# A change to a kernel

A Trainium2 kernel in Tile for eight cores. Each change is traced through the code before it is run; then its result is given, and at the end why.

## The inputs

From the reference program:

~~~python
kernel_name = 'mk_adj_preln_d1_adj_r2_b8da49'
_drawn_inputs = setup_float32
def setup_float32(seed: int=0):
    np.random.seed(seed)
    _w = jnp.asarray
    def _rec_inputs():
        import jax
        import jax.numpy as jnp
        _gk = jax.random.key(0)
        x = 7.22e-05 + 1 * jax.random.normal(jax.random.fold_in(_gk, 1), (32, 256, 1024), jnp.float32)
        _w = (1.0 + jnp.arange(256, dtype=jnp.float32)) ** (-0.5)
        _w = _w / _w.mean()
        _pij = jnp.clip(0.0078125 * _w[:, None] * _w[None, :], 0.0, 1.0)
        _a = jax.random.uniform(jax.random.fold_in(_gk, 2), (256, 256)) < _pij
        _a = jnp.logical_or(_a, jnp.swapaxes(_a, -1, -2))
        _a = jnp.logical_or(_a, jnp.eye(256, dtype=bool))
        _af = _a.astype(jnp.float32)
        _af = _af * jax.random.uniform(jax.random.fold_in(_gk, 3), (256, 256), jnp.float32, 0.05, 0.0885215)
        adj = _af
        return (x, adj)
    x, adj = _rec_inputs()
    def _L0_gnn_setup():
        import jax, jax.numpy as jnp
        import numpy as np
        B, S, N = (8, 256, 1024)
        HID = 256
        K = 8
        def _construct_adj(x, k):
            Bn, Sn, Nn = x.shape
            fv = x.mean(axis=1)
            nf = fv / jnp.linalg.norm(fv, axis=1, keepdims=True)
            sim = nf[:, :, None] * nf[:, None, :]
            kk = min(k, Nn - 1)
            _, idx = jax.lax.top_k(sim, kk + 1)
            idx = idx[..., 1:]
            b_ix = jnp.arange(Bn)[:, None, None]
            r_ix = jnp.arange(Nn)[None, :, None]
            adj = jnp.zeros((Bn, Nn, Nn), x.dtype).at[b_ix, r_ix, idx].set(1.0)
            adj = jnp.maximum(adj, jnp.swapaxes(adj, 1, 2))
            d = jnp.arange(Nn)
            adj = adj.at[:, d, d].set(1.0)
            return adj
        def _gc(x, adj, W, b):
            deg = adj.sum(axis=2, keepdims=True)
            deg = jnp.where(deg == 0, jnp.ones_like(deg), deg)
            h = x @ W.T + b
            return jnp.einsum('bij,bjh->bih', adj / deg, h)
        key = jax.random.key(0)
        k0, k1, k2 = jax.random.split(key, 3)
        x = jax.random.normal(k0, (B, S, N), jnp.float32)
        W1 = jax.random.normal(k1, (HID, S), jnp.float32) * 0.02
        b1 = jnp.zeros((HID,), jnp.float32)
        W2 = jax.random.normal(k2, (S, HID), jnp.float32) * 0.02
        b2 = jnp.zeros((S,), jnp.float32)
        return {'x': x, 'W1': W1, 'b1': b1, 'W2': W2, 'b2': b2}
    _L0_gnn_all = _L0_gnn_setup()
    _L0_gnn_in = {k: v for k, v in _L0_gnn_all.items() if k in ('b1', 'b2')}
    del _L0_gnn_all
    return {'x': x, 'adj': adj, 'L0_gnn_b1': _L0_gnn_in['b1'], 'L0_gnn_b2': _L0_gnn_in['b2']}
def setup_float32(seed=0):
    import zlib
    import numpy as np
    out = dict(_drawn_inputs(seed))
    spreads = {'L0_gnn_b1': (0.0, 0.555), 'L0_gnn_b2': (0.0, 0.1)}
    factors = {}
    for name, (base, spread) in spreads.items():
        noise = np.random.default_rng([zlib.crc32(name.encode()), seed]).standard_normal(out[name].shape)
        drawn = base * np.exp(spread * noise) if base else spread * noise
        out[name] = jnp.asarray(drawn.astype(out[name].dtype))
    for name, factor in factors.items():
        out[name] = (out[name] * factor).astype(out[name].dtype)
    return out
def setup_inputs():
    return {k: jnp.asarray(v).astype(jnp.bfloat16) for k, v in setup_float32(0).items()}
~~~

## The kernel

This version passes the check below.

~~~python
from concourse import mybir
from concourse.masks import make_identity
from concourse.replica_groups import (
    CoreAddress,
    get_dma_mask_from_physical,
    logical_to_physical_core_id,
)
ACT = mybir.ActivationFunctionType
OP = mybir.AluOpType
BF = mybir.dt.bfloat16
F32 = mybir.dt.float32
NB = 4
EPS = 1e-5
BIG = 1.0e30
LOWEST = -3.0e38
def input_shard_spec():
    return {"x": (("core_a", "core_b", "hbm"), None, None)}
def kernel(tc, ins, outs):
    nc = tc.nc
    x, adj, b1, b2 = ins["x"], ins["adj"], ins["L0_gnn_b1"], ins["L0_gnn_b2"]
    out = outs[0]
    v, s, g, t = nc.vector, nc.scalar, nc.gpsimd, nc.tensor
    with (
        tc.sbuf_pool(name="const", bufs=1) as cp,
        tc.sbuf_pool(name="big", bufs=1) as bp,
        tc.sbuf_pool(name="work", bufs=2) as wp,
        tc.psum_pool(name="mm", bufs=5) as mm,
        tc.psum_pool(name="sm", bufs=1) as sm,
    ):
        xs = [bp.tile([128, 2, 1024], BF, name=f"x{b}") for b in range(NB)]
        os_ = [bp.tile([128, 2, 1024], BF, name=f"o{b}") for b in range(NB)]
        recv = [bp.tile([128, 7, 2, 1024], BF, name=f"rv{b}") for b in range(NB)]
        def load_x(b):
            for st in range(2):
                nc.sync.dma_start(out=xs[b][:, st, :], in_=x[b, st * 128 : (st + 1) * 128, :])
        load_x(0)
        w = cp.tile([128, 2, 256], BF, name="w")
        nc.scalar.dma_start(out=w[:], in_=adj.rearrange("(a p) n -> p a n", p=128))
        bb = cp.tile([128, 2, 2], BF, name="bb")
        nc.scalar.dma_start(out=bb[:, 0, :], in_=b1.rearrange("(a p) -> p a", p=128))
        nc.scalar.dma_start(out=bb[:, 1, :], in_=b2.rearrange("(a p) -> p a", p=128))
        for b in range(1, NB):
            load_x(b)
        ident = cp.tile([128, 128], BF, name="ident")
        make_identity(nc, ident[:])
        delta = cp.tile([8, 8], F32, name="delta")
        g.tensor_copy(out=delta[:], in_=ident[0:8, 0:8])
        half = cp.tile([8, 128], F32, name="half")
        g.memset(half[:], 0.5)
        sel = cp.tile([8, 8, 128], BF, name="sel")
        g.tensor_scalar(
            out=sel[:],
            in0=ident[0:8, 0:8].unsqueeze(2).to_broadcast([8, 8, 128]),
            scalar1=-BIG,
            scalar2=None,
            op0=OP.mult,
        )
        eps = cp.tile([128, 1], F32, name="eps")
        g.memset(eps[:], EPS)
        zeros = cp.tile([128, 512], BF, name="zeros")
        g.memset(zeros[:], 0.0)
        bias = cp.tile([128, 2, 2], F32, name="bias")
        v.tensor_copy(out=bias[:], in_=bb[:])
        wt = cp.tile([128, 2, 256], BF, name="wt")
        ws = cp.tile([128, 2, 256], BF, name="ws")
        for a in range(2):
            for c in range(2):
                tp = sm.tile([128, 128], BF, name="tp", tag="misc")
                t.transpose(tp[:], w[:, a, c * 128 : (c + 1) * 128], ident[:])
                v.tensor_copy(out=wt[:, c, a * 128 : (a + 1) * 128], in_=tp[:])
        v.tensor_scalar(out=ws[:], in0=wt[:], scalar1=1.0 / 9.0, scalar2=None, op0=OP.mult)
        rz = [cp.tile([128, 2, 64], BF, name=f"rz{i}") for i in range(2)]
        mt2 = [cp.tile([128, 8, 2], BF, name=f"mt{i}") for i in range(2)]
        for i in range(2):
            g.memset(rz[i][:], 0.0)
            g.memset(mt2[i][:], 1.0)
        def compute(b):
            xb, ob = xs[b], os_[b]
            rzb, mt = rz[b % 2], mt2[b % 2]
            st6 = wp.tile([128, 2, 2, 6], F32, name="st6")
            mv = wp.tile([128, 2, 2], F32, name="mv")
            for st in range(2):
                for h in range(2):
                    v.bn_stats(out=st6[:, st, h, :], in_=xb[:, st, h * 512 : (h + 1) * 512])
                v.bn_aggr(out=mv[:, st, :], in_=st6[:, st, :, :])
            u = wp.tile([128, 2, 1024], BF, name="u")
            for st in range(2):
                v.tensor_scalar(
                    out=u[:, st, :], in0=xb[:, st, :], scalar1=mv[:, st, 0:1], scalar2=mv[:, st, 0:1],
                    op0=OP.max, op1=OP.subtract,
                )
            sd = wp.tile([128, 2], F32, name="sd")
            s.activation(out=sd[:], in_=mv[:, :, 1], func=ACT.Sqrt, bias=eps[:], scale=1.0)
            r = wp.tile([128, 2], F32, name="r")
            v.reciprocal(out=r[:], in_=sd[:])
            v.tensor_copy(
                out=rzb[:, :, 0:64:9], in_=r[:].unsqueeze(2).to_broadcast([128, 2, 8])
            )
            wr = wp.tile([128, 2, 256], BF, name="wr")
            for st in range(2):
                v.tensor_scalar(
                    out=wr[:, st, :], in0=wt[:, st, :], scalar1=r[:, st : st + 1], scalar2=1.0 / 9.0,
                    op0=OP.mult, op1=OP.mult,
                )
            f8 = sm.tile([8, 128], F32, name="f8", tag="f8")
            for st in range(2):
                for q in range(8):
                    t.matmul(
                        f8[:], rzb[:, st, q * 8 : q * 8 + 8], u[:, st, q * 128 : (q + 1) * 128],
                        start=(st == 0 and q == 0), stop=(st == 1 and q == 7),
                    )
            misc = sm.tile([128, 512], F32, name="misc", tag="misc")
            ft = misc[:, 0:8]
            p1s = wp.tile([128, 8, 256], BF, name="p1s")
            for qq in range(4):
                pt = mm.tile([128, 2, 256], F32, name="pt", tag="mm")
                for i in range(2):
                    q = qq * 2 + i
                    for st in range(2):
                        t.matmul(
                            pt[:, i, :], u[:, st, q * 128 : (q + 1) * 128], wr[:, st, :],
                            start=(st == 0), stop=(st == 1),
                        )
                    for st in range(2):
                        t.matmul(
                            ft[:, q : q + 1], u[:, st, q * 128 : (q + 1) * 128], rzb[:, st, 0:1],
                            start=(st == 0), stop=(st == 1),
                        )
                s.activation(out=p1s[:, qq * 2 : qq * 2 + 2, :], in_=pt[:], func=ACT.Copy)
            p1 = {}
            for h in range(2):
                for kt in range(2):
                    p = mm.tile([128, 512], F32, name="p1", tag="mm")
                    p1[kt, h] = p
                    for st in range(2):
                        t.matmul(
                            p[:], wr[:, st, kt * 128 : (kt + 1) * 128], u[:, st, h * 512 : (h + 1) * 512],
                            start=(st == 0), stop=False, skip_group_check=True,
                        )
            c16 = wp.tile([8, 16], F32, name="c16")
            f8b = wp.tile([8, 128], F32, name="f8b")
            v.max(out=c16[:, 0:8], in_=f8[:])
            v.match_replace(out=f8b[:], in_to_replace=c16[:, 0:8], in_values=f8[:], imm_value=LOWEST)
            v.max(out=c16[:, 8:16], in_=f8b[:])
            dd = wp.tile([8, 8, 10], F32, name="dd")
            v.tensor_tensor(
                out=dd[:], in0=c16[:, 0:10].unsqueeze(1).to_broadcast([8, 8, 10]),
                in1=delta[:].unsqueeze(2).to_broadcast([8, 8, 10]), op=OP.mult,
            )
            rr = sm.tile([128, 80], F32, name="rr", tag="rr")
            t.matmul(rr[:], half[:], dd[:].rearrange("p a b -> p (a b)"), start=True, stop=True)
            v16 = wp.tile([128, 16], F32, name="v16")
            rb = wp.tile([128, 80], F32, name="rb")
            v.max(out=v16[:, 0:8], in_=rr[:])
            v.match_replace(out=rb[:], in_to_replace=v16[:, 0:8], in_values=rr[:], imm_value=LOWEST)
            v.max(out=v16[:, 8:16], in_=rb[:])
            thr = wp.tile([128, 2], F32, name="thr")
            v.tensor_tensor(out=thr[:], in0=v16[:, 0:16:8], in1=v16[:, 1:16:8], op=OP.add)
            gt = wp.tile([128, 8], F32, name="gt")
            v.tensor_scalar(out=gt[:], in0=ft, scalar1=thr[:, 0:1], scalar2=None, op0=OP.is_lt)
            v.scalar_tensor_tensor(
                out=mt[:, :, 0], in0=ft, scalar=thr[:, 1:2], in1=gt[:], op0=OP.is_gt, op1=OP.mult
            )
            g8 = wp.tile([8, 128], F32, name="g8")
            m8 = wp.tile([8, 128], BF, name="m8")
            v.tensor_scalar(out=g8[:], in0=f8[:], scalar1=thr[0:8, 0:1], scalar2=None, op0=OP.is_lt)
            v.scalar_tensor_tensor(
                out=m8[:], in0=f8[:], scalar=thr[0:8, 1:2], in1=g8[:], op0=OP.is_gt, op1=OP.mult
            )
            mbd = wp.tile([8, 8, 128], BF, name="mbd")
            g.tensor_tensor(
                out=mbd[:], in0=m8[:].unsqueeze(1).to_broadcast([8, 8, 128]),
                in1=ident[0:8, 0:8].unsqueeze(2).to_broadcast([8, 8, 128]), op=OP.mult,
            )
            for h in range(2):
                for kt in range(2):
                    for q in range(4):
                        t.matmul(
                            p1[kt, h][:, q * 128 : (q + 1) * 128], sel[:, h * 4 + q, :], m8[:],
                            start=False, stop=(q == 3), skip_group_check=True,
                        )
            ss = sm.tile([128, 2, 2], F32, name="ss", tag="rr")
            for kt in range(2):
                for q in range(8):
                    t.matmul(
                        ss[:, kt, :], p1s[:, q, kt * 128 : (kt + 1) * 128], mt[:, q, :],
                        start=(q == 0), stop=(q == 7),
                    )
            d1 = wp.tile([128, 2], F32, name="d1")
            v.tensor_tensor(out=d1[:], in0=ss[:, :, 0], in1=bias[:, 0, :], op=OP.add)
            ht = wp.tile([128, 2], F32, name="ht")
            v.scalar_tensor_tensor(
                out=ht[:], in0=ss[:, :, 1], scalar=9.0 / 1024.0, in1=bias[:, 0, :], op0=OP.mult, op1=OP.add
            )
            h8 = wp.tile([128, 2], BF, name="h8")
            v.tensor_scalar(out=h8[:], in0=ht[:], scalar1=0.0, scalar2=8.0, op0=OP.max, op1=OP.mult)
            wv = wp.tile([128, 2], F32, name="wv")
            v.tensor_scalar(
                out=wv[:], in0=h8[:], scalar1=9.0 / 1024.0 - 1.0, scalar2=None, op0=OP.mult
            )
            e1p = misc[:, 16:18]
            for so in range(2):
                for kt in range(2):
                    t.matmul(
                        e1p[:, so : so + 1], ws[:, kt, so * 128 : (so + 1) * 128], h8[:, kt : kt + 1],
                        start=(kt == 0), stop=(kt == 1),
                    )
            e1 = wp.tile([128, 2], F32, name="e1")
            v.tensor_tensor(out=e1[:], in0=e1p, in1=bias[:, 1, :], op=OP.add)
            h1 = wp.tile([128, 2, 1024], BF, name="h1")
            sums = wp.tile([128, 2, 2], F32, name="sums")
            for h in range(2):
                s.activation(
                    out=h1[:, 0, h * 512 : (h + 1) * 512], in_=p1[0, h][:], func=ACT.Relu,
                    bias=d1[:, 0:1], accum_out=sums[:, 0, h : h + 1],
                )
                v.scalar_tensor_tensor(
                    out=h1[:, 1, h * 512 : (h + 1) * 512], in0=p1[1, h][:], scalar=d1[:, 1:2], in1=zeros[:],
                    op0=OP.add, op1=OP.max, accum_out=sums[:, 1, h : h + 1],
                )
            ts_ = wp.tile([128, 2], F32, name="ts")
            v.tensor_tensor(out=ts_[:], in0=sums[:, :, 0], in1=sums[:, :, 1], op=OP.add)
            v2 = wp.tile([128, 2, 8], BF, name="v2")
            v.scalar_tensor_tensor(
                out=v2[:], in0=ts_[:].unsqueeze(2).to_broadcast([128, 2, 8]), scalar=9.0 / 1024.0,
                in1=wv[:].unsqueeze(2).to_broadcast([128, 2, 8]), op0=OP.mult, op1=OP.add,
            )
            qp = misc[0:8, 256:512]
            for kt in range(2):
                t.matmul(qp, v2[:, kt, :], ws[:, kt, :], start=(kt == 0), stop=(kt == 1))
            qs = wp.tile([8, 256], BF, name="qs")
            s.activation(out=qs[:], in_=qp, func=ACT.Copy)
            for so in range(2):
                for h in range(2):
                    p2 = mm.tile([128, 512], F32, name="p2", tag="mm")
                    hs = slice(h * 512, (h + 1) * 512)
                    for kt in range(2):
                        t.matmul(
                            p2[:], ws[:, kt, so * 128 : (so + 1) * 128], h1[:, kt, hs],
                            start=(kt == 0), stop=False,
                        )
                    if h == 0:
                        t.matmul(p2[:], ident[:], xb[:, so, hs], start=False, stop=False)
                    t.matmul(
                        p2[:], qs[:, so * 128 : (so + 1) * 128], mbd[:, h * 4 : h * 4 + 4, :].rearrange("p a b -> p (a b)"),
                        start=False, stop=True,
                    )
                    if h == 0:
                        s.activation(
                            out=ob[:, so, hs], in_=p2[:], func=ACT.Identity, bias=e1[:, so : so + 1]
                        )
                    else:
                        v.scalar_tensor_tensor(
                            out=ob[:, so, hs], in0=p2[:], scalar=e1[:, so : so + 1], in1=xb[:, so, hs],
                            op0=OP.add, op1=OP.add,
                        )
        for b in range(NB):
            compute(b)
        with tc.collective(
            replica_groups=[list(range(8))], shared_outs=[rv[:] for rv in recv], sems=7 * NB
        ) as cc:
            for arm in tc.SwitchCoreId([mybir.EngineType.Pool, mybir.EngineType.SP], n=128):
                me = arm.logical % 8
                base = arm.logical - me
                phys = [logical_to_physical_core_id(base + q, arm.node_id_4) for q in range(8)]
                if me == 0:
                    cc.wait_entry_barrier(synchronizes=[])
                    masks = [get_dma_mask_from_physical(phys[q], phys[0]) for q in range(8)]
                    for b in range(NB):
                        for so in range(2):
                            nc.sync.dma_start(
                                out=out[b, so * 128 : (so + 1) * 128, :], in_=os_[b][:, so, :]
                            )
                        for q in range(1, 8):
                            cc.wait_inc(
                                cc.sems[b * 7 + q - 1], 2 * masks[q].bit_count(),
                                acquire=[recv[b][:, q - 1]],
                            )
                            nc.sync.dma_start(
                                out=out[q * NB + b].rearrange("(a p) n -> p a n", p=128),
                                in_=recv[b][:, q - 1],
                            )
                else:
                    dst = CoreAddress.from_physical(phys[0])
                    mask = get_dma_mask_from_physical(phys[me], phys[0])
                    for b in range(NB):
                        for so in range(2):
                            cc.remote_dma(
                                recv[b][:, me - 1, so, :], os_[b][:, so, :],
                                remote_sem=cc.sems[b * 7 + me - 1],
                                pid=dst.pnc, routing_id=dst.rid, dma_engine_mask=mask,
                            )
~~~

## The check

Each version is built for the chip and then run in the instruction-level simulator with its race detector on. The run must end, and the outputs must be finite and agree with the reference within bounds. A version can fail by a data race, a semaphore race, a deadlock, NaN or inf, wrong values, a read of memory that it has not written, or a refusal by the build. The simulator fills memory that was never written with NaN and refuses most reads of bytes that still belong to an earlier tile. Tile gives a tile its slot at its first write; tiles of one tag take their slots in the order in which the code first writes them, while other ready work may be reordered; a deadlock over slots is found when the kernel is built.

## Change 1, to the kernel above

~~~diff
--- before.py
+++ after.py
@@ -13,6 +13,7 @@
 EPS = 1e-5
 BIG = 1.0e30
 LOWEST = -3.0e38
+N_WARM = 12
 def input_shard_spec():
     return {"x": (("core_a", "core_b", "hbm"), None, None)}
 def kernel(tc, ins, outs):
@@ -24,249 +25,300 @@
         tc.sbuf_pool(name="const", bufs=1) as cp,
         tc.sbuf_pool(name="big", bufs=1) as bp,
         tc.sbuf_pool(name="work", bufs=2) as wp,
-        tc.psum_pool(name="mm", bufs=5) as mm,
+        tc.psum_pool(name="pp", bufs=4) as pp,
+        tc.psum_pool(name="pq", bufs=2) as pq,
         tc.psum_pool(name="sm", bufs=1) as sm,
     ):
         xs = [bp.tile([128, 2, 1024], BF, name=f"x{b}") for b in range(NB)]
         os_ = [bp.tile([128, 2, 1024], BF, name=f"o{b}") for b in range(NB)]
         recv = [bp.tile([128, 7, 2, 1024], BF, name=f"rv{b}") for b in range(NB)]
-        def load_x(b):
-            for st in range(2):
-                nc.sync.dma_start(out=xs[b][:, st, :], in_=x[b, st * 128 : (st + 1) * 128, :])
-        load_x(0)
         w = cp.tile([128, 2, 256], BF, name="w")
-        nc.scalar.dma_start(out=w[:], in_=adj.rearrange("(a p) n -> p a n", p=128))
         bb = cp.tile([128, 2, 2], BF, name="bb")
-        nc.scalar.dma_start(out=bb[:, 0, :], in_=b1.rearrange("(a p) -> p a", p=128))
-        nc.scalar.dma_start(out=bb[:, 1, :], in_=b2.rearrange("(a p) -> p a", p=128))
-        for b in range(1, NB):
-            load_x(b)
         ident = cp.tile([128, 128], BF, name="ident")
-        make_identity(nc, ident[:])
         delta = cp.tile([8, 8], F32, name="delta")
-        g.tensor_copy(out=delta[:], in_=ident[0:8, 0:8])
         half = cp.tile([8, 128], F32, name="half")
-        g.memset(half[:], 0.5)
         sel = cp.tile([8, 8, 128], BF, name="sel")
-        g.tensor_scalar(
-            out=sel[:],
-            in0=ident[0:8, 0:8].unsqueeze(2).to_broadcast([8, 8, 128]),
-            scalar1=-BIG,
-            scalar2=None,
-            op0=OP.mult,
-        )
         eps = cp.tile([128, 1], F32, name="eps")
-        g.memset(eps[:], EPS)
+        tiny = cp.tile([128, 1], F32, name="tiny")
         zeros = cp.tile([128, 512], BF, name="zeros")
-        g.memset(zeros[:], 0.0)
         bias = cp.tile([128, 2, 2], F32, name="bias")
-        v.tensor_copy(out=bias[:], in_=bb[:])
         wt = cp.tile([128, 2, 256], BF, name="wt")
         ws = cp.tile([128, 2, 256], BF, name="ws")
-        for a in range(2):
-            for c in range(2):
-                tp = sm.tile([128, 128], BF, name="tp", tag="misc")
-                t.transpose(tp[:], w[:, a, c * 128 : (c + 1) * 128], ident[:])
-                v.tensor_copy(out=wt[:, c, a * 128 : (a + 1) * 128], in_=tp[:])
-        v.tensor_scalar(out=ws[:], in0=wt[:], scalar1=1.0 / 9.0, scalar2=None, op0=OP.mult)
         rz = [cp.tile([128, 2, 64], BF, name=f"rz{i}") for i in range(2)]
         mt2 = [cp.tile([128, 8, 2], BF, name=f"mt{i}") for i in range(2)]
-        for i in range(2):
-            g.memset(rz[i][:], 0.0)
-            g.memset(mt2[i][:], 1.0)
-        def compute(b):
-            xb, ob = xs[b], os_[b]
-            rzb, mt = rz[b % 2], mt2[b % 2]
-            st6 = wp.tile([128, 2, 2, 6], F32, name="st6")
-            mv = wp.tile([128, 2, 2], F32, name="mv")
+        with (
+            tc.manual_schedule(),
+            tc.collective(
+                replica_groups=[list(range(8))], shared_outs=[rv[:] for rv in recv], sems=7 * NB
+            ) as cc,
+        ):
             for st in range(2):
+                nc.sync.dma_start(out=xs[0][:, st, 0:512], in_=x[0, st * 128 : (st + 1) * 128, 0:512])
+                s.dma_start(out=xs[0][:, st, 512:1024], in_=x[0, st * 128 : (st + 1) * 128, 512:1024])
+            nc.sync.dma_start(out=w[:], in_=adj.rearrange("(a p) n -> p a n", p=128))
+            for b in range(1, NB):
+                nc.sync.dma_start(out=xs[b][:], in_=x[b].rearrange("(a p) n -> p a n", p=128))
+            v.memset(eps[:], EPS)
+            s.activation(out=tiny[:], in_=eps[:], func=ACT.Sqrt)
+            s.dma_start(out=bb[:, 0, :], in_=b1.rearrange("(a p) -> p a", p=128))
+            s.dma_start(out=bb[:, 1, :], in_=b2.rearrange("(a p) -> p a", p=128))
+            v.memset(zeros[:], 0.0)
+            for i in range(2):
+                v.memset(rz[i][:], 0.0)
+                v.memset(mt2[i][:], 1.0)
+            v.memset(half[:], 0.5)
+            make_identity(nc, ident[:])
+            g.tensor_copy(out=delta[:], in_=ident[0:8, 0:8])
+            g.tensor_scalar(
+                out=sel[:],
+                in0=ident[0:8, 0:8].unsqueeze(2).to_broadcast([8, 8, 128]),
+                scalar1=-BIG, scalar2=None, op0=OP.mult,
+            )
+            for _ in range(N_WARM):
+                wm = pq.tile([128, 512], F32, name="wm", tag="pq")
+                t.matmul(wm[:], zeros[:, 0:128], zeros[:], start=True, stop=True)
+            wtp = sm.tile([128, 2, 256], BF, name="wtp", tag="misc")
+            st6s, mvs = {}, {}
+            def bn(b, st, h):
+                if (b, 0) not in st6s:
+                    st6s[b, 0] = wp.tile([128, 2, 2, 6], F32, name="st6")
+                    mvs[b] = wp.tile([128, 2, 2], F32, name="mv")
+                v.bn_stats(out=st6s[b, 0][:, st, h, :], in_=xs[b][:, st, h * 512 : (h + 1) * 512])
+                st6s.setdefault(b, set()).add((st, h))
+            def bn_missing(b, st):
+                done = st6s.get(b, set())
                 for h in range(2):
-                    v.bn_stats(out=st6[:, st, h, :], in_=xb[:, st, h * 512 : (h + 1) * 512])
-                v.bn_aggr(out=mv[:, st, :], in_=st6[:, st, :, :])
-            u = wp.tile([128, 2, 1024], BF, name="u")
-            for st in range(2):
-                v.tensor_scalar(
-                    out=u[:, st, :], in0=xb[:, st, :], scalar1=mv[:, st, 0:1], scalar2=mv[:, st, 0:1],
-                    op0=OP.max, op1=OP.subtract,
-                )
-            sd = wp.tile([128, 2], F32, name="sd")
-            s.activation(out=sd[:], in_=mv[:, :, 1], func=ACT.Sqrt, bias=eps[:], scale=1.0)
-            r = wp.tile([128, 2], F32, name="r")
-            v.reciprocal(out=r[:], in_=sd[:])
-            v.tensor_copy(
-                out=rzb[:, :, 0:64:9], in_=r[:].unsqueeze(2).to_broadcast([128, 2, 8])
-            )
-            wr = wp.tile([128, 2, 256], BF, name="wr")
-            for st in range(2):
-                v.tensor_scalar(
-                    out=wr[:, st, :], in0=wt[:, st, :], scalar1=r[:, st : st + 1], scalar2=1.0 / 9.0,
-                    op0=OP.mult, op1=OP.mult,
-                )
-            f8 = sm.tile([8, 128], F32, name="f8", tag="f8")
-            for st in range(2):
-                for q in range(8):
-                    t.matmul(
-                        f8[:], rzb[:, st, q * 8 : q * 8 + 8], u[:, st, q * 128 : (q + 1) * 128],
-                        start=(st == 0 and q == 0), stop=(st == 1 and q == 7),
-                    )
-            misc = sm.tile([128, 512], F32, name="misc", tag="misc")
-            ft = misc[:, 0:8]
-            p1s = wp.tile([128, 8, 256], BF, name="p1s")
-            for qq in range(4):
-                pt = mm.tile([128, 2, 256], F32, name="pt", tag="mm")
-                for i in range(2):
-                    q = qq * 2 + i
-                    for st in range(2):
+                    if (st, h) not in done:
+                        bn(b, st, h)
+            def compute(b):
+                xb, ob = xs[b], os_[b]
+                rzb, mt = rz[b % 2], mt2[b % 2]
+                def fill(st, h):
+                    if b + 1 < NB:
+                        bn(b + 1, st, h)
+                u = wp.tile([128, 2, 1024], BF, name="u")
+                sd = wp.tile([128, 2], F32, name="sd")
+                r = wp.tile([128, 2], F32, name="r")
+                wr = wp.tile([128, 2, 256], BF, name="wr")
+                bn_missing(b, 0)
+                mv = mvs[b]
+                def aggr(st):
+                    v.bn_aggr(out=mv[:, st, :], in_=st6s[b, 0][:, st, :, :])
+                    s.activation(
+                        out=sd[:, st : st + 1], in_=mv[:, st, 1:2], func=ACT.Sqrt, bias=eps[:], scale=1.0
+                    )
+                def mk_u(st):
+                    v.tensor_scalar(
+                        out=u[:, st, :], in0=xb[:, st, :], scalar1=mv[:, st, 0:1], scalar2=mv[:, st, 0:1],
+                        op0=OP.max, op1=OP.subtract,
+                    )
+                def mk_r(st):
+                    v.reciprocal(
+                        out=rzb[:, st, 0:64:9], in_=sd[:, st : st + 1].to_broadcast([128, 8])
+                    )
+                    v.reciprocal(out=r[:, st : st + 1], in_=sd[:, st : st + 1])
+                def mk_wr(st):
+                    v.tensor_scalar(
+                        out=wr[:, st, :], in0=wt[:, st, :], scalar1=r[:, st : st + 1], scalar2=1.0 / 9.0,
+                        op0=OP.mult, op1=OP.mult,
+                    )
+                aggr(0)
+                bn_missing(b, 1)
+                if b == 0:
+                    for a in range(2):
+                        for c in range(2):
+                            t.transpose(
+                                wtp[:, c, a * 128 : (a + 1) * 128], w[:, a, c * 128 : (c + 1) * 128], ident[:]
+                            )
+                    s.activation(out=wt[:], in_=wtp[:], func=ACT.Copy)
+                mk_u(0)
+                aggr(1)
+                mk_r(0)
+                mk_u(1)
+                mk_wr(0)
+                mk_r(1)
+                mk_wr(1)
+                if b == 0:
+                    s.activation(out=ws[:], in_=wtp[:], func=ACT.Copy, scale=1.0 / 9.0)
+                f8 = sm.tile([8, 128], F32, name="f8", tag="f8")
+                def mk_f8(st):
+                    for q in range(8):
                         t.matmul(
-                            pt[:, i, :], u[:, st, q * 128 : (q + 1) * 128], wr[:, st, :],
-                            start=(st == 0), stop=(st == 1),
+                            f8[:], rzb[:, st, q * 8 : q * 8 + 8], u[:, st, q * 128 : (q + 1) * 128],
+                            start=(st == 0 and q == 0), stop=(st == 1 and q == 7),
                         )
-                    for st in range(2):
+                p1 = {}
+                def mk_p1(st):
+                    for h in range(2):
+                        for kt in range(2):
+                            if st == 0:
+                                p1[kt, h] = pp.tile([128, 512], F32, name="p1", tag="pp")
+                            t.matmul(
+                                p1[kt, h][:], wr[:, st, kt * 128 : (kt + 1) * 128],
+                                u[:, st, h * 512 : (h + 1) * 512],
+                                start=(st == 0), stop=False, skip_group_check=True,
+                            )
+                mk_f8(0)
+                mk_p1(0)
+                mk_f8(1)
+                c16 = wp.tile([8, 16], F32, name="c16")
+                f8b = wp.tile([8, 128], F32, name="f8b")
+                v.max(out=c16[:, 0:8], in_=f8[:])
+                v.match_replace(out=f8b[:], in_to_replace=c16[:, 0:8], in_values=f8[:], imm_value=LOWEST)
+                v.max(out=c16[:, 8:16], in_=f8b[:])
+                dd = wp.tile([8, 8, 10], F32, name="dd")
+                v.tensor_tensor(
+                    out=dd[:], in0=c16[:, 0:10].unsqueeze(1).to_broadcast([8, 8, 10]),
+                    in1=delta[:].unsqueeze(2).to_broadcast([8, 8, 10]), op=OP.mult,
+                )
+                misc = sm.tile([128, 512], F32, name="misc", tag="misc")
+                ft = misc[:, 0:8]
+                rr = misc[:, 32:112]
+                ss = misc[:, 128:132].rearrange("p (a b) -> p a b", a=2)
+                e1p = misc[:, 144:146]
+                qp = misc[0:8, 256:512]
+                p1s = wp.tile([128, 8, 256], BF, name="p1s")
+                for qq in range(4):
+                    pt = pq.tile([128, 2, 256], F32, name="pt", tag="pq")
+                    for i in range(2):
+                        q = qq * 2 + i
+                        for st in range(2):
+                            t.matmul(
+                                pt[:, i, :], u[:, st, q * 128 : (q + 1) * 128], wr[:, st, :],
+                                start=(st == 0), stop=(st == 1),
+                            )
+                        for st in range(2):
+                            t.matmul(
+                                ft[:, q : q + 1], u[:, st, q * 128 : (q + 1) * 128], rzb[:, st, 0:1],
+                                start=(st == 0), stop=(st == 1),
+                            )
+                    s.activation(out=p1s[:, qq * 2 : qq * 2 + 2, :], in_=pt[:], func=ACT.Copy)
+                t.matmul(rr, half[:], dd[:].rearrange("p a b -> p (a b)"), start=True, stop=True)
+                mk_p1(1)
+                v16 = wp.tile([128, 16], F32, name="v16")
+                rb = wp.tile([128, 80], F32, name="rb")
+                v.max(out=v16[:, 0:8], in_=rr)
+                v.match_replace(out=rb[:], in_to_replace=v16[:, 0:8], in_values=rr, imm_value=LOWEST)
+                v.max(out=v16[:, 8:16], in_=rb[:])
+                thr = wp.tile([128, 2], F32, name="thr")
+                v.tensor_tensor(out=thr[:], in0=v16[:, 0:16:8], in1=v16[:, 1:16:8], op=OP.add)
+                gt = wp.tile([128, 8], F32, name="gt")
+                g8 = wp.tile([8, 128], F32, name="g8")
+                m8 = wp.tile([8, 128], BF, name="m8")
+                v.tensor_scalar(out=gt[:], in0=ft, scalar1=thr[:, 0:1], scalar2=None, op0=OP.is_lt)
+                v.tensor_scalar(out=g8[:], in0=f8[:], scalar1=thr[0:8, 0:1], scalar2=None, op0=OP.is_lt)
+                v.scalar_tensor_tensor(
+                    out=mt[:, :, 0], in0=ft, scalar=thr[:, 1:2], in1=gt[:], op0=OP.is_gt, op1=OP.mult
+                )
+                v.scalar_tensor_tensor(
+                    out=m8[:], in0=f8[:], scalar=thr[0:8, 1:2], in1=g8[:], op0=OP.is_gt, op1=OP.mult
+                )
+                mbd = wp.tile([8, 8, 128], BF, name="mbd")
+                g.tensor_tensor(
+                    out=mbd[:], in0=m8[:].unsqueeze(1).to_broadcast([8, 8, 128]),
+                    in1=ident[0:8, 0:8].unsqueeze(2).to_broadcast([8, 8, 128]), op=OP.mult,
+                )
+                for kt in range(2):
+                    for q in range(8):
                         t.matmul(
-                            ft[:, q : q + 1], u[:, st, q * 128 : (q + 1) * 128], rzb[:, st, 0:1],
-                            start=(st == 0), stop=(st == 1),
+                            ss[:, kt, :], p1s[:, q, kt * 128 : (kt + 1) * 128], mt[:, q, :],
+                            start=(q == 0), stop=(q == 7),
                         )
-                s.activation(out=p1s[:, qq * 2 : qq * 2 + 2, :], in_=pt[:], func=ACT.Copy)
-            p1 = {}
-            for h in range(2):
-                for kt in range(2):
-                    p = mm.tile([128, 512], F32, name="p1", tag="mm")
-                    p1[kt, h] = p
-                    for st in range(2):
-                        t.matmul(
-                            p[:], wr[:, st, kt * 128 : (kt + 1) * 128], u[:, st, h * 512 : (h + 1) * 512],
-                            start=(st == 0), stop=False, skip_group_check=True,
-                        )
-            c16 = wp.tile([8, 16], F32, name="c16")
-            f8b = wp.tile([8, 128], F32, name="f8b")
-            v.max(out=c16[:, 0:8], in_=f8[:])
-            v.match_replace(out=f8b[:], in_to_replace=c16[:, 0:8], in_values=f8[:], imm_value=LOWEST)
-            v.max(out=c16[:, 8:16], in_=f8b[:])
-            dd = wp.tile([8, 8, 10], F32, name="dd")
-            v.tensor_tensor(
-                out=dd[:], in0=c16[:, 0:10].unsqueeze(1).to_broadcast([8, 8, 10]),
-                in1=delta[:].unsqueeze(2).to_broadcast([8, 8, 10]), op=OP.mult,
-            )
-            rr = sm.tile([128, 80], F32, name="rr", tag="rr")
-            t.matmul(rr[:], half[:], dd[:].rearrange("p a b -> p (a b)"), start=True, stop=True)
-            v16 = wp.tile([128, 16], F32, name="v16")
-            rb = wp.tile([128, 80], F32, name="rb")
-            v.max(out=v16[:, 0:8], in_=rr[:])
-            v.match_replace(out=rb[:], in_to_replace=v16[:, 0:8], in_values=rr[:], imm_value=LOWEST)
-            v.max(out=v16[:, 8:16], in_=rb[:])
-            thr = wp.tile([128, 2], F32, name="thr")
-            v.tensor_tensor(out=thr[:], in0=v16[:, 0:16:8], in1=v16[:, 1:16:8], op=OP.add)
-            gt = wp.tile([128, 8], F32, name="gt")
-            v.tensor_scalar(out=gt[:], in0=ft, scalar1=thr[:, 0:1], scalar2=None, op0=OP.is_lt)
-            v.scalar_tensor_tensor(
-                out=mt[:, :, 0], in0=ft, scalar=thr[:, 1:2], in1=gt[:], op0=OP.is_gt, op1=OP.mult
-            )
-            g8 = wp.tile([8, 128], F32, name="g8")
-            m8 = wp.tile([8, 128], BF, name="m8")
-            v.tensor_scalar(out=g8[:], in0=f8[:], scalar1=thr[0:8, 0:1], scalar2=None, op0=OP.is_lt)
-            v.scalar_tensor_tensor(
-                out=m8[:], in0=f8[:], scalar=thr[0:8, 1:2], in1=g8[:], op0=OP.is_gt, op1=OP.mult
-            )
-            mbd = wp.tile([8, 8, 128], BF, name="mbd")
-            g.tensor_tensor(
-                out=mbd[:], in0=m8[:].unsqueeze(1).to_broadcast([8, 8, 128]),
-                in1=ident[0:8, 0:8].unsqueeze(2).to_broadcast([8, 8, 128]), op=OP.mult,
-            )
-            for h in range(2):
-                for kt in range(2):
-                    for q in range(4):
-                        t.matmul(
-                            p1[kt, h][:, q * 128 : (q + 1) * 128], sel[:, h * 4 + q, :], m8[:],
-                            start=False, stop=(q == 3), skip_group_check=True,
-                        )
-            ss = sm.tile([128, 2, 2], F32, name="ss", tag="rr")
-            for kt in range(2):
-                for q in range(8):
-                    t.matmul(
-                        ss[:, kt, :], p1s[:, q, kt * 128 : (kt + 1) * 128], mt[:, q, :],
-                        start=(q == 0), stop=(q == 7),
-                    )
-            d1 = wp.tile([128, 2], F32, name="d1")
-            v.tensor_tensor(out=d1[:], in0=ss[:, :, 0], in1=bias[:, 0, :], op=OP.add)
-            ht = wp.tile([128, 2], F32, name="ht")
-            v.scalar_tensor_tensor(
-                out=ht[:], in0=ss[:, :, 1], scalar=9.0 / 1024.0, in1=bias[:, 0, :], op0=OP.mult, op1=OP.add
-            )
-            h8 = wp.tile([128, 2], BF, name="h8")
-            v.tensor_scalar(out=h8[:], in0=ht[:], scalar1=0.0, scalar2=8.0, op0=OP.max, op1=OP.mult)
-            wv = wp.tile([128, 2], F32, name="wv")
-            v.tensor_scalar(
-                out=wv[:], in0=h8[:], scalar1=9.0 / 1024.0 - 1.0, scalar2=None, op0=OP.mult
-            )
-            e1p = misc[:, 16:18]
-            for so in range(2):
-                for kt in range(2):
-                    t.matmul(
-                        e1p[:, so : so + 1], ws[:, kt, so * 128 : (so + 1) * 128], h8[:, kt : kt + 1],
-                        start=(kt == 0), stop=(kt == 1),
-                    )
-            e1 = wp.tile([128, 2], F32, name="e1")
-            v.tensor_tensor(out=e1[:], in0=e1p, in1=bias[:, 1, :], op=OP.add)
-            h1 = wp.tile([128, 2, 1024], BF, name="h1")
-            sums = wp.tile([128, 2, 2], F32, name="sums")
-            for h in range(2):
-                s.activation(
-                    out=h1[:, 0, h * 512 : (h + 1) * 512], in_=p1[0, h][:], func=ACT.Relu,
-                    bias=d1[:, 0:1], accum_out=sums[:, 0, h : h + 1],
-                )
+                for h in range(2):
+                    for kt in range(2):
+                        for q in range(4):
+                            t.matmul(
+                                p1[kt, h][:, q * 128 : (q + 1) * 128], sel[:, h * 4 + q, :], m8[:],
+                                start=False, stop=(q == 3), skip_group_check=True,
+                            )
+                fill(0, 0)
+                if b == 0:
+                    v.tensor_copy(out=bias[:], in_=bb[:])
+                d1 = wp.tile([128, 2], F32, name="d1")
+                ht = wp.tile([128, 2], F32, name="ht")
+                h8 = wp.tile([128, 2], BF, name="h8")
+                wv = wp.tile([128, 2], F32, name="wv")
+                e1 = wp.tile([128, 2], F32, name="e1")
+                v.tensor_tensor(out=d1[:], in0=ss[:, :, 0], in1=bias[:, 0, :], op=OP.add)
                 v.scalar_tensor_tensor(
-                    out=h1[:, 1, h * 512 : (h + 1) * 512], in0=p1[1, h][:], scalar=d1[:, 1:2], in1=zeros[:],
-                    op0=OP.add, op1=OP.max, accum_out=sums[:, 1, h : h + 1],
-                )
-            ts_ = wp.tile([128, 2], F32, name="ts")
-            v.tensor_tensor(out=ts_[:], in0=sums[:, :, 0], in1=sums[:, :, 1], op=OP.add)
-            v2 = wp.tile([128, 2, 8], BF, name="v2")
-            v.scalar_tensor_tensor(
-                out=v2[:], in0=ts_[:].unsqueeze(2).to_broadcast([128, 2, 8]), scalar=9.0 / 1024.0,
-                in1=wv[:].unsqueeze(2).to_broadcast([128, 2, 8]), op0=OP.mult, op1=OP.add,
-            )
-            qp = misc[0:8, 256:512]
-            for kt in range(2):
-                t.matmul(qp, v2[:, kt, :], ws[:, kt, :], start=(kt == 0), stop=(kt == 1))
-            qs = wp.tile([8, 256], BF, name="qs")
-            s.activation(out=qs[:], in_=qp, func=ACT.Copy)
-            for so in range(2):
-                for h in range(2):
-                    p2 = mm.tile([128, 512], F32, name="p2", tag="mm")
-                    hs = slice(h * 512, (h + 1) * 512)
+                    out=ht[:], in0=ss[:, :, 1], scalar=9.0 / 1024.0, in1=bias[:, 0, :],
+                    op0=OP.mult, op1=OP.add,
+                )
+                h1 = wp.tile([128, 2, 1024], BF, name="h1")
+                sums = wp.tile([128, 2, 2], F32, name="sums")
+                def relu(h):
+                    s.activation(
+                        out=h1[:, 0, h * 512 : (h + 1) * 512], in_=p1[0, h][:], func=ACT.Relu,
+                        bias=d1[:, 0:1], accum_out=sums[:, 0, h : h + 1],
+                    )
+                    v.scalar_tensor_tensor(
+                        out=h1[:, 1, h * 512 : (h + 1) * 512], in0=p1[1, h][:], scalar=d1[:, 1:2],
+                        in1=zeros[:], op0=OP.add, op1=OP.max, accum_out=sums[:, 1, h : h + 1],
+                    )
+                relu(0)
+                v.tensor_scalar(out=h8[:], in0=ht[:], scalar1=0.0, scalar2=8.0, op0=OP.max, op1=OP.mult)
+                for so in range(2):
                     for kt in range(2):
                         t.matmul(
-                            p2[:], ws[:, kt, so * 128 : (so + 1) * 128], h1[:, kt, hs],
-                            start=(kt == 0), stop=False,
+                            e1p[:, so : so + 1], ws[:, kt, so * 128 : (so + 1) * 128], h8[:, kt : kt + 1],
+                            start=(kt == 0), stop=(kt == 1),
                         )
-                    if h == 0:
-                        t.matmul(p2[:], ident[:], xb[:, so, hs], start=False, stop=False)
-                    t.matmul(
-                        p2[:], qs[:, so * 128 : (so + 1) * 128], mbd[:, h * 4 : h * 4 + 4, :].rearrange("p a b -> p (a b)"),
-                        start=False, stop=True,
-                    )
-                    if h == 0:
-                        s.activation(
-                            out=ob[:, so, hs], in_=p2[:], func=ACT.Identity, bias=e1[:, so : so + 1]
+                relu(1)
+                v.tensor_scalar(
+                    out=wv[:], in0=h8[:], scalar1=9.0 / 1024.0 - 1.0, scalar2=None, op0=OP.mult
+                )
+                ts_ = wp.tile([128, 2], F32, name="ts")
+                v.tensor_tensor(out=ts_[:], in0=sums[:, :, 0], in1=sums[:, :, 1], op=OP.add)
+                v2 = wp.tile([128, 2, 8], BF, name="v2")
+                v.scalar_tensor_tensor(
+                    out=v2[:], in0=ts_[:].unsqueeze(2).to_broadcast([128, 2, 8]), scalar=9.0 / 1024.0,
+                    in1=wv[:].unsqueeze(2).to_broadcast([128, 2, 8]), op0=OP.mult, op1=OP.add,
+                )
+                v.tensor_tensor(out=e1[:], in0=e1p, in1=bias[:, 1, :], op=OP.add)
+                p2 = {}
+                def mk_p2(h):
+                    hs = slice(h * 512, (h + 1) * 512)
+                    for so in range(2):
+                        pool, tag = (pq, "pq") if h == 0 else (pp, "pp")
+                        p2[so, h] = pool.tile([128, 512], F32, name="p2", tag=tag)
+                        for kt in range(2):
+                            t.matmul(
+                                p2[so, h][:], ws[:, kt, so * 128 : (so + 1) * 128], h1[:, kt, hs],
+                                start=(kt == 0), stop=False,
+                            )
+                        if h == 0:
+                            t.matmul(p2[so, h][:], ident[:], xb[:, so, hs], start=False, stop=False)
+                mk_p2(0)
+                mk_p2(1)
+                for kt in range(2):
+                    t.matmul(qp, v2[:, kt, :], ws[:, kt, :], start=(kt == 0), stop=(kt == 1))
+                qs = wp.tile([8, 256], BF, name="qs")
+                s.activation(out=qs[:], in_=qp, func=ACT.Copy)
+                fill(0, 1)
+                for so in range(2):
+                    for h in range(2):
+                        t.matmul(
+                            p2[so, h][:], qs[:, so * 128 : (so + 1) * 128],
+                            mbd[:, h * 4 : h * 4 + 4, :].rearrange("p a b -> p (a b)"),
+                            start=False, stop=True,
                         )
-                    else:
-                        v.scalar_tensor_tensor(
-                            out=ob[:, so, hs], in0=p2[:], scalar=e1[:, so : so + 1], in1=xb[:, so, hs],
-                            op0=OP.add, op1=OP.add,
-                        )
-        for b in range(NB):
-            compute(b)
-        with tc.collective(
-            replica_groups=[list(range(8))], shared_outs=[rv[:] for rv in recv], sems=7 * NB
-        ) as cc:
-            for arm in tc.SwitchCoreId([mybir.EngineType.Pool, mybir.EngineType.SP], n=128):
-                me = arm.logical % 8
-                base = arm.logical - me
-                phys = [logical_to_physical_core_id(base + q, arm.node_id_4) for q in range(8)]
-                if me == 0:
-                    cc.wait_entry_barrier(synchronizes=[])
-                    masks = [get_dma_mask_from_physical(phys[q], phys[0]) for q in range(8)]
-                    for b in range(NB):
+                for so in range(2):
+                    s.activation(
+                        out=ob[:, so, 0:512], in_=p2[so, 0][:], func=ACT.Identity, bias=e1[:, so : so + 1]
+                    )
+                    v.scalar_tensor_tensor(
+                        out=ob[:, so, 512:1024], in0=p2[so, 1][:], scalar=e1[:, so : so + 1],
+                        in1=xb[:, so, 512:1024], op0=OP.add, op1=OP.add,
+                    )
+            def ship(b):
+                for arm in tc.SwitchCoreId([mybir.EngineType.Pool, mybir.EngineType.SP], n=128):
+                    me = arm.logical % 8
+                    base = arm.logical - me
+                    phys = [logical_to_physical_core_id(base + q, arm.node_id_4) for q in range(8)]
+                    if me == 0:
+                        if b == 0:
+                            cc.wait_entry_barrier(synchronizes=[])
+                        masks = [get_dma_mask_from_physical(phys[q], phys[0]) for q in range(8)]
                         for so in range(2):
                             nc.sync.dma_start(
                                 out=out[b, so * 128 : (so + 1) * 128, :], in_=os_[b][:, so, :]
@@ -280,13 +332,15 @@
                                 out=out[q * NB + b].rearrange("(a p) n -> p a n", p=128),
                                 in_=recv[b][:, q - 1],
                             )
-                else:
-                    dst = CoreAddress.from_physical(phys[0])
-                    mask = get_dma_mask_from_physical(phys[me], phys[0])
-                    for b in range(NB):
+                    else:
+                        dst = CoreAddress.from_physical(phys[0])
+                        mask = get_dma_mask_from_physical(phys[me], phys[0])
                         for so in range(2):
                             cc.remote_dma(
                                 recv[b][:, me - 1, so, :], os_[b][:, so, :],
                                 remote_sem=cc.sems[b * 7 + me - 1],
                                 pid=dst.pnc, routing_id=dst.rid, dma_engine_mask=mask,
                             )
+            for b in range(NB):
+                compute(b)
+                ship(b)
~~~

### Trace

1. Hunks in order.
 - Hunk 1 adds `N_WARM = 12`.
 - Hunk 2 replaces PSUM pool `mm` (5 banks) by `pp` (4) and `pq` (2). It drops tag `rr`, so `sm` holds `misc` and `f8`.
 - It puts everything under `tc.manual_schedule()` and an early `tc.collective`, moves memsets to VectorE, and splits the first load over two queues.
 - It adds warm matmuls into `wm` and gathers four transposes into `wtp`.
 - It computes statistics of the next batch early (`fill`) and splits `sd`, `r`, `wr` and `rzb` per `st`.
 - It packs `rr` and `ss` into `misc` beside `ft`, `e1p` and `qp`, and reorders PE work and `p2`.
 - The transfer becomes `ship(b)`, one core switch per batch. Hunk 3 re-indents its sender arm.

2. PSUM space. `pp` 4 + `pq` 2 + `sm` 2 tags × 1 = 8 banks. `wtp` is [128,2,256] bf16, 1024 bytes, within one bank; `p1`, `p2`, `pt`, `wm` and `misc` are each 2048 bytes. That equals the eight banks the Trainium skill gives per partition. SBUF growth is only `tiny`, 4 bytes of payload.

3. Are bytes read before they are written? `zeros` is set by `v.memset(zeros[:], 0.0)` before the `wm` loop. `eps` is set before `tiny`. `ident` comes from `make_identity` before `delta`, `sel` and the transposes. `bias` is copied from `bb` in batch 0 before `d1`. `wt` is written by `s.activation(out=wt[:], in_=wtp[:], ...)` before `mk_wr(0)`; `ws` comes before `e1p`. The two halves 0:512 and 512:1024 for `st` 0 and 1 cover `xs[0]`. No gap remains.

4. The bookkeeping of `bn`. At b=0, `bn_missing(0, 0)` takes an empty set, so h=0 and h=1 both run, and the tiles are created at the first call under key `(0, 0)`. The set lives under key `0`, so the keys do not collide. `bn_missing(0, 1)` finds {(0,0),(0,1)} and runs both remaining halves. In compute(0), `fill(0, 0)` and `fill(0, 1)` make batch 1's tiles and fill st=0. In compute(1), `bn_missing(1, 0)` does nothing and `bn_missing(1, 1)` does two. At b=3 `fill` is empty, because `b + 1 < NB` is false. Every half is counted once before its `bn_aggr`.

5. Slots of `st6` and `mv`: two buffers. Batch b+1's `st6` is first written inside compute(b) and its `mv` in `aggr(0)` of compute(b+1), each taking the slot of b-1, whose last readers `aggr` and `mk_u` stand earlier in program order. This does not block.

6. Could fixed program order deadlock over PSUM slots? In `pq`, 12 `wm` tiles have no readers; each is done when its matmul ends. Then `pt` qq=0..3, each evacuated by the ScalarE copy right behind it: qq=2 waits for the copy of qq=0, which waits only on PE work already issued. `p2[0,0]` and `p2[1,0]` take the two slots after the copies of qq=2 and 3. In `pp`, the four `p1` tiles (0,0),(1,0),(0,1),(1,1) fill the pool, and `p2[0,1]`, `p2[1,1]` follow `relu(0)` and `relu(1)`, both traced before `mk_p2(1)`. The next batch's `p1` tiles wait on `relu` and on the `ob` evacuations, all earlier in the text. Every release precedes the request that needs it.

7. `misc` against `wtp`. The first `ft` matmul of batch 0 must wait for the `ws` activation, the last reader of `wtp`. That activation follows `sd` column 1, which needs only `aggr(1)` on VectorE. VectorE before it waits on loads alone, and `mk_wr(0)` waits on `wt`, an earlier ScalarE item. There is no cycle.

8. Do accumulation groups in the `misc` bank destroy each other? The Trainium skill's PSUM page states that a start clears written-bits over the whole bank in the touched quadrants, leaving data alone.
 - For each q, `ft` does st=0 then st=1 with no other `misc` matmul between; the next q starts when this sum is finished.
 - `rr` is a single matmul.
 - `ss` runs q=0..7 for kt=0, then for kt=1.
 - `e1p` runs kt=0,1 per column, and `qp` kt=0,1.
 No group is open while another starts. Columns 0:8, 32:112, 128:132, 144:146 and 256:512 are disjoint.

9. Are groups in other banks now interleaved? `f8` stays open across `mk_p1(0)`, in its own bank. Each `p1` opens at st=0, stays open over `pt`, `ft` and `rr`, takes st=1 in `mk_p1(1)`, then the `sel` sums; each has a bank to itself, so no foreign start clears it. `p2[so, h]` stays open over `qp` with four separate banks. In `pt`, i=1's start clears bits of i=0 after i=0 has finished. Sums are whole.

10. Bank collisions. VectorE reads `ft` and `rr` while PE later writes `ss` into the same bank, and `e1p` is read while `qp` may be written. All are views of the one tile `misc`, and Tile orders same-bank pairs of different engines within a tensor. The price is waiting. Could that waiting close a loop? `e1` precedes `qp` in the text, and `e1` waits for the older `e1p` matmuls; none points backwards. `relu` reads `p1[0,h]` on ScalarE and `p1[1,h]` on VectorE, different banks.

11. Operands. `v.reciprocal` writes `rzb[:, st, 0:64:9]`: indices 0,9,...,63, eight elements, from `sd[:, st : st + 1].to_broadcast([128, 8])`, eight as well; bf16 output to SBUF is legal. The transposes write bf16 at byte offsets 512c+256a with 128 elements, unit step and word aligned, so the paired-slot rule of the PSUM page does no harm. ScalarE reads bf16 PSUM, which is allowed. GpSimd touches only SBUF. `scale=1.0 / 9.0` on Copy gives wtp/9, the same factor as before. `tiny` uses Sqrt with a default bias; that default's construction is not printed.

12. Values. `mk_p1(1)` precedes the `sel` matmuls, so -1e30 is added to a completed projection, as before. `gt`, `mt`, `g8` and `m8` only change order. In `p2`, h=0 gets the identity residual and h=1 gets `xb[:, so, 512:1024]` on VectorE. `rz[b % 2]` off-diagonals stay zero, since only stride-9 places are rewritten. Nothing differs numerically.

13. `ship`. For q and b, the semaphore `b * 7 + q - 1` covers 0..27 of 28, each awaited once for `2 * masks[q].bit_count()`, the total of two `remote_dma` calls (so=0,1). No partial count is awaited, so no foreign increment can meet a wait. On core 0 the barrier is taken once, at `b == 0`, before its first receive. `recv` has no earlier access and `os_[b]` is written once, so early sends overwrite nothing.

14. Could `ship` in mid-program hang? On core 0, SP blocks in ship(0) on peers; all input loads were issued ahead of it. Even if Pool blocks too, `mbd` of batch 1 is only delayed: senders wait on their own `os_[b]`, not on core 0's compute. Sender Pool waits for `os_[0]`, whose `mbd` is already behind it. How the core switch and the early collective behave under `manual_schedule` is left out of the print.

15. Weighing. No fault was found. The riskiest new access is the shared `misc` bank, closed by groups finishing one at a time in PE order and by being views of one tile; next is `p2` taking `pp` slots, closed by `relu(1)` preceding `mk_p2(1)`. What remains uncertain is builder behaviour around the four core switches. The forecast is a pass.

Verdict before the run: it passes the check (chance of passing: 79 in 100).

### Result

The version was refused by the build.

~~~text
ValueError: Not accumulating in float32! This might be a precision bug. Fix or silence `with nc.allow_low_precision(reason=...):`
~~~

## Trying a fix

The message objects to an accumulation that is not in float32 and names no line. The likely source is `mk_r`, whose first `v.reciprocal` writes `rzb[:, st, 0:64:9]`. `rzb` is `rz[b % 2]`, a BF tile. Before the change the only reciprocal wrote the F32 tile `r`, and `v.tensor_copy` rounded it into `rzb`. The change computes eight bf16 reciprocals straight from `sd` and a separate F32 one. The other new operations either write F32 or have bf16-output forms that the passing version already used: transposes, ScalarE Copy, `tensor_scalar`. A repair can compute the reciprocal in F32 and round afterwards. Taking it once into `r[:, st : st + 1]` and copying that to the eight stride-9 places does so, and keeps the split per `st`. No other printed reciprocal has a bf16 output.

~~~diff
--- before.py
+++ after.py
@@ -114,8 +114,8 @@
                     )
                 def mk_r(st):
-                    v.reciprocal(
-                        out=rzb[:, st, 0:64:9], in_=sd[:, st : st + 1].to_broadcast([128, 8])
-                    )
                     v.reciprocal(out=r[:, st : st + 1], in_=sd[:, st : st + 1])
+                    v.tensor_copy(
+                        out=rzb[:, st, 0:64:9], in_=r[:, st : st + 1].to_broadcast([128, 8])
+                    )
                 def mk_wr(st):
                     v.tensor_scalar(
~~~

Both former reciprocals become one F32 reciprocal and one plain copy, the form that passed before, with eight elements on each side. The copy reads `r` right after its write, and Tile supplies that dependency. No tile or bank is added. The values match the old path, rounded once to bf16. The remaining risk is a second fault behind the first, in the fixed schedule or the four core switches, which the build had not yet reached. A pass is the likelier outcome. Chance of passing: 73 in 100.

The patched version passed the check.

The run confirms that the one F32 `v.reciprocal` with a copy passes; the patched version was not run on a chip. The patch cures the fault for the check. It gives up the direct write into `rzb`: the copy now waits for `r`. "The other new operations either write F32 or have bf16-output forms that the passing version already used: transposes, ScalarE Copy, `tensor_scalar`" leaves out `v.memset`, which now writes bf16 `zeros`, `rz` and `mt2`; GpSimd filled them before.

## Why change 1 failed

The patch takes away only the `v.reciprocal` that writes the BF tile `rzb`, and the build then accepts the kernel, so that call drew the message. This builder wants an F32 output from `v.reciprocal` unless the low-precision allowance that the message names surrounds it. The earlier kernel was protected by its two-step form, `v.reciprocal(out=r[:], in_=sd[:])` and then a rounding `v.tensor_copy`.

On a chip. The build refuses this version, so no program exists and nothing reaches a chip.

The trace in hindsight. Step 11 went wrong. It quoted the right line, counted eight elements on both sides, and added "bf16 output to SBUF is legal". That tested shape, memory and engine access but assumed that any VectorE operation may write bf16 without a builder's objection. The check's own list of failures includes a refusal by the build. Putting `BF` of `rz` beside F32 `r` would have shown that no reciprocal in the earlier kernel wrote bf16. Bf16 outputs of `v.tensor_scalar` in that kernel vouch for that operation only.

Step 1 lists `wr` among the newly split tiles, but the earlier kernel already wrote it per `st`.

Step 14 speaks of blocking on peers: `cc.wait_inc` itself holds no engine by default; the DMA that reads `recv` waits.

To carry over. When a change makes a `v.reciprocal` write a bf16 tile, for instance by fusing an F32 one with a later copy, check the output dtype against the builder's low-precision check. Bf16 outputs of other VectorE operations in a passing kernel do not show that the reciprocal is accepted.
